# A change to a kernel

A Trainium2 kernel in raw Bass. Each change is traced through the code before it is run; then its result is given, and at the end why.

## The inputs

The reference program's inputs, by name, type and shape:

~~~text
x: float32 [3125, 128]
src: int32 [53125]
dst: int32 [53125]
edge_type_16: int32 [53125]
edge_type_32: int32 [53125]
L0_gnn_self_weight: float32 [128, 128]
L0_gnn_bases: float32 [2, 128, 128]
L0_gnn_base_weights: float32 [16, 2]
L1_gnn_basis: float32 [2, 4, 128, 128]
L1_gnn_comp: float32 [2, 32, 4]
L1_gnn_loop_w: float32 [2, 128, 128]
L1_gnn_bias: float32 [2, 128]
L2_gnn_W: float32 [128, 128]
L2_gnn_b: float32 [128]
L3_gnn_Wq: float32 [128, 128]
L3_gnn_bq: float32 [128]
L3_gnn_Wk: float32 [128, 128]
L3_gnn_bk: float32 [128]
L3_gnn_Wv: float32 [128, 128]
L3_gnn_bv: float32 [128]
~~~

## The kernel

This version passes the check below. Parts that the changes do not touch are left out, as marked.

~~~python
from contextlib import ExitStack
import concourse.bass as bass
from concourse import mybir
F32 = mybir.dt.float32
BF16 = mybir.dt.bfloat16
I32 = mybir.dt.int32
U16 = mybir.dt.uint16
U8 = mybir.dt.uint8
ALU = mybir.AluOpType
ACT = mybir.ActivationFunctionType
AX_X = mybir.AxisListType.X
P = 128
N = 3125
E = 53125
D = 128
NT = 25
NP = NT * P
EC = 416
EP = EC * P
HALF = EC // 2
R16, R32 = 16, 32
HEADS, HD = 8, 16
BLK = 32
FW = 12
F_SRC, F_C0, F_C1, F_C2, F_OK = 0, 1, 3, 7, 11
NCO = F_OK - F_C0
RING = 32
GRP = 8
WRING = 4
SCAP = E + NT + BLK + 3 * RING
DEGS = 64
PAD_DST = 4095
HIST = 64
PIECE = 16
BIG = 3.0e38
LOW = -1.0e30
EPS = 1e-5
C_ID = 0
C_TRIL = C_ID + P
C_TRIU = C_TRIL + P
# ... lines 41 to 43 left out
C_REL = C_I32 + BLK
C_EPS = C_REL + 1
C_ONE = C_EPS + 1
C_NODE = C_ONE + P
C_W = C_NODE + NT
# ... lines 49 to 64 left out
def program(nc, a, out):
    ctx = ExitStack()
    pre = ExitStack()
    def sb(name, shape, dt=F32, stack=ctx):
        return stack.enter_context(nc.sbuf_tensor(name, shape, dt))
    def psum(name, shape, stack=ctx):
        return stack.enter_context(nc.psum_tensor(name, shape, F32))
    def sem(name):
        return ctx.enter_context(nc.semaphore(name))
    def dram(name, shape, dt=F32):
        return nc.dram_tensor(name, shape, dt).ap()
    def bc(ap, axis, n):
        ap = ap.unsqueeze(axis)
        return ap.broadcast_to([*ap.shape[:axis], n, *ap.shape[axis + 1:]])
    with ctx:
# ... lines 80 to 82 left out
        stream_d = [dram(f"stream{i}_d", [P // 2, SCAP, FW]) for i in range(2)]
        h_d = [a["x"]] + [dram(f"h{i}_d", [NP, D]) for i in range(1, 4)]
        kv_d = dram("kv_d", [NP, 2 * D])
        con = sb("con", [P, C_W])
        ident = con[:, C_ID:C_ID + P]
# ... lines 88 to 91 left out
        w_basis = sb("w_basis", [P, 2, 4, D])
        w_loop = sb("w_loop", [P, 2, D])
        w_lin = sb("w_lin", [P, D])
        w_qkv = sb("w_qkv", [P, 3 * D])
        b_rows = sb("b_rows", [1, 6 * D])
        node = sb("node", [P, NT, 4], I32)
        starts = sb("starts", [1, NT + 2], I32)
        X = sb("X", [P, NT, D])
        H = sb("H", [P, NT, D])
        flag = sb("flag", [1, 1], I32)
        deg = node[:, :, 2].bitcast(F32)
        ids = node[:, :, 0]
        s_ww = sem("s_ww")
# ... lines 105 to 134 left out
        other = sb("other", [P, DEGS], F32, pre)
        posf = sb("posf", [P, NT], F32, pre)
        pos = sb("pos", [P, NT], I32, pre)
        nrec = sb("nrec", [P, NT, 4], I32, pre)
        tmax = sb("tmax", [NT, 2], F32, pre)
        srow = sb("srow", [1, 2 * NT], F32, pre)
        zslots = sb("zslots", [P, 3 * RING * FW], F32, pre)
        bcur = sb("bcur", [P, 2], F32, pre)
        bidx = sb("bidx", [P, 1], I32, pre)
        bbuf = sb("bbuf", [P, BLK, FW], F32, pre)
        bmask = sb("bmask", [P, BLK], F32, pre)
        p_hist = psum("p_hist", [HIST, HIST], pre)
        p_small = psum("p_small", [P, 512], pre)
        p_co = psum("p_co", [P, 2, 512], pre)
        V_SUMS, V_ROWS = 7, 9
        def tile_slots(eng, t):
            lo = eng.value_load(starts[0:1, bass.ds(t, 1)], min_val=0, max_val=E + NT)
            hi = eng.value_load(starts[0:1, bass.ds(t + 1, 1)], min_val=1, max_val=E + NT)
            return lo, hi
        block = nc.Block()
        with block:
            @block.sync
            def _(sp):
                sp.dma_start(dst_s[:], a["dst"]).then_inc(s_in, 16)
                sp.dma_start(con[:], a["con"]).then_inc(s_con, 16)
                for i in range(8):
                    if i >= 2:
                        sp.wait_ge(s_typfree, i - 1)
                    for half in range(2):
                        for name, p0, n in (("t16", 0, R16), ("t32", R16, 64 - R16)):
                            m0 = i * (P // 8)
                            s = a[name][m0:m0 + P // 8, half * HALF:(half + 1) * HALF]
                            sp.dma_start(typ[64 * half + p0:64 * half + p0 + n, i % 2, :, :],
                                         s.partition_broadcast(n)).then_inc(s_typ[i % 2], 16)
                sp.dma_start(src_s[:], a["src"]).then_inc(s_w, 16)
                sp.dma_start(wrel[:], a["wrel"]).then_inc(s_w, 16)
                sp.wait_ge(s_v, V_ROWS)
                sp.dma_start(hist_d[0].rearrange("(a b) -> a b", b=HIST), hdeg[:, 0, :]).then_inc(s_hd, 16)
                sp.dma_start(hist_d[1].rearrange("(a b) -> a b", b=HIST), hdeg[:, 2, :]).then_inc(s_hd, 16)
                sp.wait_ge(s_hd, 32)
                sp.dma_start(dn[:, 0, :], hist_d[0, 0:NP].rearrange("(p t) -> p t", t=NT)).then_inc(s_dn, 16)
                sp.dma_start(dn[:, 1, :], hist_d[1, 0:NP].rearrange("(p t) -> p t", t=NT)).then_inc(s_dn, 16)
                sp.wait_ge(s_nd, 16 * NT)
                sp.dma_start(node[:], node_d.rearrange("(t p) w -> p t w", p=P)).then_inc(s_node, 16)
                sp.wait_ge(s_rec, 1)
                sp.dma_start(rec_d[0:EP].rearrange("(p c) w -> p c w", c=EC), rec[:]).then_inc(s_recd, 16)
                sp.dma_start(rec_d[EP:EP + BLK], recpad[:]).then_inc(s_recd, 16)
                sp.wait_ge(s_starts, 1)
                total = sp.value_load(starts[0:1, NT:NT + 1], min_val=NT, max_val=E + NT)
                for i in range(2):
                    sp.dma_start(stream_d[i][:, bass.ds(total, 3 * RING), :],
                                 zslots[64 * i:64 * i + 64].rearrange("p (s w) -> p s w", w=FW)).then_inc(s_bw, 16)
                items = sp.alloc_register("items")
                sp.reg_mov(items, 1)
                with sp.Fori(0, NT) as t:
                    lo, hi = tile_slots(sp, t)
                    with sp.Fori(lo, hi, BLK) as s0:
                        done = sp.snap(items, min_val=1, max_val=E)
                        sp.wait_ge(s_bw, done * 32)
                        sp.nop(nofuse=True)
                        sp.wait_ge(s_bm, done + 1)
                        for i in range(2):
                            sp.dma_start(stream_d[i][:, bass.ds(s0, BLK), :], bbuf[64 * i:64 * i + 64]).then_inc(s_bw, 16)
                        sp.reg_add(items, items, 1)
                done = sp.snap(items, min_val=1, max_val=E)
                sp.wait_ge(s_bw, done * 32)
                sp.nop(nofuse=True)
            @block.vector
            def _(dve):
                count = [0]
                def link(ins):
                    count[0] += 1
                    ins.then_inc(s_v, 1)
                    dve.wait_ge(s_v, count[0])
# ... lines 209 to 267 left out
                with dve.Fori(0, HALF // 16) as i:
                    for half in range(2):
                        dve.wait_ge(s_co, i * 2 + half + 1)
                        c0 = i * 16 + half * 8
                        parts = p_co[:, half, 0:8 * 6 * NCO].rearrange("p (c k f s) -> p c k f s", k=2, f=NCO, s=3)
                        for k in range(2):
                            last = dve.tensor_reduce(rec[:, bass.ds(c0 + k * HALF, 8), F_C0:F_OK], parts[:, :, k],
                                                     AX_X, ALU.add)
                        last.then_inc(s_coused, 1)
                link(dve.memset(tmax[:], 0.0))
                dve.sem_inc(s_rec, 1)
# ... lines 279 to 283 left out
                link(dve.tensor_copy(srow[:, 0:NT], p_small[0:1, 256:256 + NT]))
                link(dve.tensor_tensor_scan(srow[:, NT:2 * NT], zer[0:1, 0:NT], srow[:, 0:NT], 0.0, ALU.add, ALU.add))
                dve.memset(starts[:, 0:1], 0)
                link(dve.tensor_copy(starts[:, 1:NT + 1], srow[:, NT:2 * NT]))
                link(dve.tensor_scalar(starts[:, NT + 1:NT + 2], starts[:, NT:NT + 1], -1.0, None, ALU.add))
                link(dve.tensor_scalar(starts[:, NT + 1:NT + 2], starts[:, NT + 1:NT + 2], -RING, None, ALU.bitwise_and))
                dve.sem_inc(s_starts, 1)
                items = dve.alloc_register("items_v")
                dve.reg_mov(items, 0)
                dve.sem_inc(s_bm, 1)
                base = count[0]
                with dve.Fori(0, NT) as t:
                    lo, hi = tile_slots(dve, t)
                    first = dve.snap(items, min_val=0, max_val=E)
                    dve.wait_ge(s_bm, first + 1)
                    dve.tensor_copy(bcur[:, 0:1], node[:, bass.ds(t, 1), 1])
                    dve.tensor_copy(bcur[:, 1:2], node[:, bass.ds(t, 1), 2].bitcast(F32)).then_inc(s_bi, 1)
                    with dve.Fori(lo, hi, BLK) as s0:
                        it = dve.snap(items, min_val=0, max_val=E)
                        dve.wait_ge(s_bi, it * 3 + t + 1)
                        dve.tensor_scalar(bmask[:], con[:, C_I32:C_I32 + BLK], bcur[:, 1:2], None, ALU.is_lt)
                        dve.tensor_scalar(bidx[:], bcur[:, 0:1], float(EP * FW), None, ALU.min).then_inc(s_bi, 1)
                        dve.wait_ge(s_bi, it * 3 + t + 2)
                        dve.tensor_scalar(bcur[:, 0:1], bcur[:, 0:1], float(BLK * FW), None, ALU.add)
                        dve.tensor_scalar(bcur[:, 1:2], bcur[:, 1:2], -float(BLK), None, ALU.add).then_inc(s_bi, 1)
                        dve.wait_ge(s_bg, it * 16 + 16)
                        dve.tensor_tensor(bbuf[:, :, 1:FW], bbuf[:, :, 1:FW], bc(bmask[:], 2, FW - 1),
                                          ALU.mult).then_inc(s_bi, 1)
                        dve.wait_ge(s_bi, it * 3 + t + 4)
                        dve.sem_inc(s_bm, 1)
                        dve.reg_add(items, items, 1)
            @block.gpsimd
            def _(pool):
                pool.wait_ge(s_pos, 2)
                for t in range(NT):
                    pool.indirect_dma_start(node_d, bass.IndirectOffsetOnAxis(ap=pos[:, t:t + 1], axis=0),
                                            nrec[:, t, :], None).then_inc(s_nd, 16)
                pool.wait_ge(s_recd, 32)
                items = pool.alloc_register("items_p")
                pool.reg_mov(items, 0)
                pool.wait_ge(s_starts, 1)
                with pool.Fori(0, NT) as t:
                    lo, hi = tile_slots(pool, t)
                    with pool.Fori(lo, hi, BLK) as s0:
                        it = pool.snap(items, min_val=0, max_val=E)
                        pool.wait_ge(s_bi, it * 3 + t + 2)
                        pool.wait_ge(s_bw, it * 32 + 32)
                        pool.nop(nofuse=True)
                        pool.indirect_dma_start(bbuf[:].rearrange("p s w -> p (s w)"), None,
                                                rec_d.rearrange("e w -> (e w)").rearrange("(a b) -> a b", b=BLK * FW),
                                                bass.IndirectOffsetOnAxis(ap=bidx[:], axis=1)).then_inc(s_bg, 16)
                        pool.reg_add(items, items, 1)
            @block.tensor
            def _(pe):
                pe.wait_ge(s_z, 1)
                pe.matmul(p_hist[:], zrow[0:1, 0:HIST], zrow[0:1, 0:HIST], start=True, stop=False)
                with pe.Fori(0, EC // PIECE // 2) as i:
                    for half in range(2):
                        pe.wait_ge(s_hi, i * 2 + half + 1)
                        for c in range(PIECE):
                            last = pe.matmul(p_hist[:], ohi[:, half, c, :], olo[:, half, c, :], start=False, stop=False)
                        last.then_inc(s_hused, 1)
                pe.matmul(p_hist[:], zrow[0:1, 0:HIST], zrow[0:1, 0:HIST], start=False, stop=True).then_inc(s_hist, 1)
                pe.wait_ge(s_v, V_SUMS)
                pe.matmul(p_small[0:HIST, 0:1], con[0:HIST, C_TRIL:C_TRIL + HIST], hdeg[:, 1, HIST - 1:HIST],
                          start=True, stop=True)
                pe.matmul(p_small[0:1, 1:2], viol1[:], con[:, C_ONE:C_ONE + 1], start=True, stop=True).then_inc(s_pe, 1)
                pe.wait_ge(s_pos, 1)
                pe.matmul(p_small[:, 64:64 + DEGS], con[:, C_TRIL:C_TRIL + P], cinc[:, 0, :], start=True, stop=False)
                pe.matmul(p_small[:, 64:64 + DEGS], con[:, C_TRIU:C_TRIU + P], cinc[:, 1, :], start=False,
                          stop=True).then_inc(s_pe, 1)
                pe.wait_ge(s_typfree, 8)
                pe.wait_ge(s_oht, 1)
                pe.sem_inc(s_coused, 2)
                with pe.Fori(0, HALF // 16) as i:
                    for half in range(2):
                        pe.wait_ge(s_coused, i * 2 + half + 1)
                        for j in range(8):
                            c = i * 16 + half * 8 + j
                            last = pe.matmul(p_co[:, half, j * 6 * NCO:(j + 1) * 6 * NCO], oht[:, :, bass.ds(c, 1)].rearrange("p m o -> p (m o)"),
                                             wsplit[:].rearrange("p f s -> p (f s)"), start=True, stop=True)
                        last.then_inc(s_co, 1)
                pe.wait_ge(s_node, 16)
                pe.transpose(p_small[0:NT, 128:256], deg, ident).then_inc(s_pe, 1)
                pe.wait_ge(s_pos, 3)
                pe.matmul(p_small[0:1, 256:256 + NT], tmax[:, 1:2], con[0:NT, 0:NT], start=True,
                          stop=True).then_inc(s_pe, 1)
            @block.scalar
            def _(act):
                for w, name in ((w_self, "w_self"), (w_bases, "w_bases"), (w_basis, "w_basis"), (w_loop, "w_loop"),
                                (w_lin, "w_lin"), (w_qkv, "w_qkv"), (b_rows, "b_rows")):
                    act.dma_start(w[:], a[name]).then_inc(s_ww, 16)
                act.wait_ge(s_ww, 16 * 7)
                act.wait_ge(s_node, 16)
                act.wait_ge(s_starts, 1)
# ... lines 379 to 381 left out
def layers(nc, ctx, out, con, zrow, w_self, w_bases, w_basis, w_loop, w_lin, w_qkv, b_rows, node, starts, X, H,
           stream_d, h_d, kv_d, tile_slots):
    def sb(name, shape, dt=F32):
        return ctx.enter_context(nc.sbuf_tensor(name, shape, dt))
    def psum(name, shape):
        return ctx.enter_context(nc.psum_tensor(name, shape, F32))
    def sem(name):
        return ctx.enter_context(nc.semaphore(name))
    def bc(ap, axis, n):
        ap = ap.unsqueeze(axis)
        return ap.broadcast_to([*ap.shape[:axis], n, *ap.shape[axis + 1:]])
    ident = con[:, C_ID:C_ID + P]
    ones_row = con[0:1, C_ONE:C_ONE + P]
    sl = sb("sl", [P, RING, FW])
    G = sb("G", [P, RING, 2 * D])
    W = sb("W", [P, WRING, 4, D])
    agg_s = sb("agg_s", [P, 4 * D])
    x_s = sb("x_s", [P, D])
    tr_s = sb("tr_s", [P, 5 * D])
    y = sb("y", [P, D])
    act_o = sb("act_o", [P, D])
# ... lines 403 to 410 left out
    KV = sb("KV", [P, NT, 2 * D])
    x3_s = sb("x3_s", [P, D])
    x3t_s = sb("x3t_s", [P, D])
    agg = psum("agg", [P, 2, 4 * D])
    tr = psum("tr", [P, 2, 4 * D])
    o = psum("o", [P, 4 * D])
    x3t = psum("x3t", [P, 4 * D])
    qkv = psum("qkv", [P, 4 * D])
    s_sl = [sem(f"s_sl{h}") for h in range(RING // GRP)]
    s_arr = [sem(f"s_arr{k}") for k in range(RING)]
    class Sems:
        def __init__(self, n):
            self.n = n
            self.arrived = sem(f"arrived{n}")
            self.used = sem(f"used{n}")
            self.w_dve, self.w_act = sem(f"w_dve{n}"), sem(f"w_act{n}")
            self.agg_ready = sem(f"agg_ready{n}")
            self.agg_copied = sem(f"agg_copied{n}")
            self.tr_ready, self.tr_copied = sem(f"tr_ready{n}"), sem(f"tr_copied{n}")
            self.o_ready = sem(f"o_ready{n}")
            self.act_o = sem(f"act_o{n}")
            self.ln = sem(f"ln{n}")
            self.std = sem(f"std{n}")
            self.done = sem(f"done{n}")
            self.stored = sem(f"stored{n}")
    def rounds(eng, slots, phases):
        last = max([d for d, _ in phases], default=0)
        def one(r):
# ... lines 439 to 447 left out
        for r in range(NT, NT + last):
            one(r)
    def wait_nth(eng, s, n):
        if not (isinstance(n, int) and n == 0):
            eng.wait_ge(s, n)
    def at(buf, t):
        return buf[:, t, :]
    def load_records(sp, m, used, last):
        def load(s0, half):
            for i in range(2):
                sp.dma_start(sl[64 * i:64 * i + 64, half * GRP:(half + 1) * GRP, :],
                             stream_d[i][:, bass.ds(s0 + half * GRP, GRP), :]).then_inc(s_sl[half], 16)
        def pass_on(s0, half):
            for k in range(half * GRP, (half + 1) * GRP):
                sp.wait_ge(s_arr[k], before + s0 * 16 // RING + 16)
                sp.sem_inc(m.arrived, 1)
        before = (last + RING) * 16 // RING * m.n
        groups = RING // GRP
        for q in range(groups - 1):
            load(0, q)
        with sp.Fori(0, last, RING) as s0:
            for q in range(groups):
                pass_on(s0, q)
                ahead = s0 if q == 0 else s0 + RING
                place = (q - 1) % groups
                for u, steps in used:
                    sp.wait_ge(u, (ahead + (place + 1) * GRP) * steps)
                sp.nop(nofuse=True)
                load(ahead, place)
        pass_on(last, 0)
        for u, steps in used:
            sp.wait_ge(u, (last + RING) * steps)
        sp.nop(nofuse=True)
        load(last, groups - 1)
        for q in range(1, groups):
            pass_on(last, q)
    def gather(pool, m, used, table, width, total):
        before = (last_group(pool) + RING) * 32 // RING * m.n
        with pool.Fori(0, total, RING) as s0:
            for half in range(RING // GRP):
                pool.wait_ge(s_sl[half], before + s0 * 32 // RING + 32)
                for k in range(half * GRP, (half + 1) * GRP):
                    for u, steps in used:
                        pool.wait_ge(u, (s0 + k + 1) * steps)
                    pool.nop(nofuse=True)
                    pool.indirect_dma_start(G[:, k, 0:width], None, table,
                                            bass.IndirectOffsetOnAxis(ap=sl[:, k, 0:1].bitcast(I32), axis=0)
                                            ).then_inc(s_arr[k], 16)
    def total_slots(eng):
        return eng.value_load(starts[0:1, NT:NT + 1], min_val=NT, max_val=E + NT)
    def last_group(eng):
        return eng.value_load(starts[0:1, NT + 1:NT + 2], min_val=0, max_val=E + NT)
    def scatter(pool, m, done, buf, table):
        for t in range(NT):
# ... lines 502 to 505 left out
    def normalise(dve, m, t, write_y):
# ... lines 507 to 511 left out
        dve.nop(nofuse=True)
# ... lines 513 to 515 left out
        dve.wait_ge(m.ln, t * 4 + 7)
        dve.tensor_scalar(at(X, t), y[:], mv[:, 0:1], rstd[:], ALU.subtract, ALU.mult).then_inc(m.done, 1)
    def residual(dve, m, t, write):
        write(at(X, t)).then_inc(m.ln, 1)
        dve.wait_ge(m.ln, t * 2 + 2)
        dve.bn_stats(bn6s[:, t, :], at(X, t)).then_inc(m.ln, 1)
    def normalise_all(dve, m):
        dve.wait_ge(m.ln, NT * 2 + 1)
        for t in range(NT):
            last = dve.bn_aggr(mvs[:, t, :], bn6s[:, t, :])
        last.then_inc(m.ln, 1)
        dve.wait_ge(m.std, 1)
        dve.reciprocal(rstds[:], stds[:]).then_inc(m.ln, 1)
        dve.wait_ge(m.ln, NT * 2 + 3)
        for t in range(NT):
            dve.tensor_scalar(X[:, t, :], X[:, t, :], mvs[:, t, 0:1], rstds[:, t:t + 1], ALU.subtract,
                              ALU.mult).then_inc(m.done, 1)
    def deviation_all(act, m):
        act.wait_ge(m.ln, NT * 2 + 2)
        act.activation(stds[:], mvs[:, :, 1], ACT.Sqrt, bias=con[:, C_EPS:C_EPS + 1], scale=1.0).then_inc(m.std, 1)
    def deviation(act, m, t):
        act.wait_ge(m.ln, t * 4 + 6)
        act.activation(std[:], mv[:, 1:2], ACT.Sqrt, bias=con[:, C_EPS:C_EPS + 1], scale=1.0).then_inc(m.std, 1)
    def sum_layer(n, table, nb, f0, weights, self_term, bias, kind):
        m = Sems(n)
        nd = min(nb, 2)
# ... lines 542 to 649 left out
        if kind == "relu_res":
# ... lines 651 to 658 left out
            def a_x3t(t):
                act = nc.scalar
                act.wait_ge(x3_tr, t + 1)
                wait_nth(act, qkv_ready, t)
                act.activation(x3t_s[:], x3t[:, 0:D], ACT.Copy).then_inc(x3t_copied, 1)
            def a_qkv(t):
                act = nc.scalar
                act.wait_ge(qkv_ready, t + 1)
                act.nop(nofuse=True)
                act.activation(at(H, t), qkv[:, 0:D], ACT.Copy, scale=float(HD) ** -0.5)
                act.activation(at(KV, t), qkv[:, D:3 * D], ACT.Copy).then_inc(kv_done, 1)
            def p_x3(t):
                pe = nc.tensor
                pe.wait_ge(x3_copied, t + 1)
                wait_nth(pe, x3t_copied, t)
                pe.transpose(x3t[:, 0:D], x3_s[:], ident).then_inc(x3_tr, 1)
            def p_qkv(t):
                pe = nc.tensor
                pe.wait_ge(x3t_copied, t + 1)
                wait_nth(pe, kv_done, t)
                pe.matmul(qkv[:, 0:3 * D], x3t_s[:], w_qkv[:], start=True, stop=False)
                pe.matmul(qkv[:, 0:3 * D], ones_row, b_rows[:, 3 * D:6 * D], start=False, stop=True).then_inc(qkv_ready, 1)
        block = nc.Block()
        with block:
            @block.sync
            def _(sp):
                load_records(sp, m, [(m.used, 1)], last_group(sp))
            @block.gpsimd
            def _(pool):
                gather(pool, m, [(m.used, 1)], table, D, total_slots(pool))
                if kind == "relu_res":
                    scatter(pool, m, kv_done, KV, kv_d)
                else:
                    scatter(pool, m, m.done, H if kind == "tanh" else X, h_d[n + 1])
            @block.tensor
            def _(pe):
                pe.sem_inc(m.used, RING)
                phases = [(1, p_transpose(pe)), (2, p_product(pe))]
                if kind == "relu_res":
                    phases += [(4, p_x3), (5, p_qkv)]
                rounds(pe, p_slots(pe), phases)
            @block.vector
            def _(dve):
                dve.sem_inc(m.ln, 1 if kind == "tanh_res" else 3)
                rounds(dve, v_slots(dve), [] if kind == "tanh" else [(3, v_result(dve))])
                if kind == "tanh_res":
                    normalise_all(dve, m)
            @block.scalar
            def _(act):
                act.preload_act_table(ACT.Tanh if kind in ("tanh", "tanh_res") else ACT.Sqrt)
                act.sem_inc(m.agg_copied, 2)
                phases = [(1, a_sums(act)), (2, a_transposed(act)), (3, a_result(act))]
                if kind == "relu_res":
                    phases += [(4, a_x3), (5, a_x3t), (6, a_qkv)]
                rounds(act, a_slots(act) if nb > nd else None, phases)
                if kind == "tanh_res":
                    deviation_all(act, m)
    def block_end(eng, reg, s0, hi):
        eng.reg_alu(reg, s0 + BLK, hi, ALU.min)
        return eng.snap(reg, min_val=1, max_val=E + NT)
    def place(g, s0):
        return (g - s0).with_bounds(min_val=0, max_val=BLK - 1)
    def attention_layer(n):
        m = Sems(n)
        k_step = sem("k_step")
        v_copied = sem("v_copied")
        sm = sem("sm")
        ex_done = sem("ex_done")
        added = sem("added")
        fin = sem("fin")
        STEPS, FINS = 13, 4
        prod = W[:, 0, 0, :]
        PV = W[:, :, 1, :]
        Vb = sb("Vb", [P, BLK, D])
        S = sb("S", [P, BLK, HEADS])
        mask = sb("mask", [P, BLK])
        lim = sb("lim", [P, BLK])
        smax = sb("smax", [P, BLK, HEADS])
        ex = sb("ex", [P, BLK + 1, HEADS])
        pr = sb("pr", [P, BLK + 1, HEADS])
# ... lines 739 to 741 left out
        z = sb("z", [P, HEADS])
        zblk = sb("zblk", [P, HEADS])
        acc = sb("acc", [P, D])
        rest = sb("rest", [P, 1])
        alpha = pr[:, BLK, :]
        heads = lambda ap: ap.rearrange("p (d h) -> p d h", h=HEADS)
        block = nc.Block()
        with block:
            @block.sync
            def _(sp):
                load_records(sp, m, [(k_step, 2), (v_copied, 1)], last_group(sp))
            @block.gpsimd
            def _(pool):
                gather(pool, m, [(k_step, 2), (v_copied, 1)], kv_d, 2 * D, total_slots(pool))
                for t in range(NT):
                    pool.wait_ge(m.done, t + 1)
                    pool.indirect_dma_start(out, bass.IndirectOffsetOnAxis(ap=node[:, t, 0:1], axis=0), X[:, t, :],
                                            None, bounds_check=N - 1, oob_is_err=False).then_inc(m.stored, 16)
                pool.wait_ge(m.stored, 16 * NT)
            @block.tensor
            def _(pe):
                pe.sem_inc(m.used, WRING)
                blocks, end_r = pe.alloc_register("blocks_pe"), pe.alloc_register("end_pe")
                pe.reg_mov(blocks, 0)
                with pe.Fori(0, NT) as t:
                    lo, hi = tile_slots(pe, t)
                    with pe.Fori(lo, hi, BLK) as s0:
                        pe.wait_ge(added, pe.snap(blocks, min_val=0, max_val=E) + 1)
                        end = block_end(pe, end_r, s0, hi)
                        pe.matmul(agg[:, 0, 0:D], zrow[0:1, 0:P], zrow[0:1, 0:D], start=True, stop=False)
                        with pe.Fori(s0, end) as g:
                            pe.wait_ge(m.w_dve, g + 1)
                            pe.matmul(agg[:, 0, 0:D], ident, PV[:, g % WRING, :], start=False,
                                      stop=False).then_inc(m.used, 1)
                        pe.matmul(agg[:, 0, 0:D], zrow[0:1, 0:P], zrow[0:1, 0:D], start=False,
                                  stop=True).then_inc(m.agg_ready, 1)
                        pe.reg_add(blocks, blocks, 1)
            @block.scalar
            def _(act):
                act.preload_act_table(ACT.Exp)
                act.sem_inc(v_copied, RING)
                blocks, end_r = act.alloc_register("blocks_act"), act.alloc_register("end_act")
                act.reg_mov(blocks, 0)
                with act.Fori(0, NT) as t:
                    lo, hi = tile_slots(act, t)
                    with act.Fori(lo, hi, BLK) as s0:
                        end = block_end(act, end_r, s0, hi)
                        act.wait_ge(m.used, s0 + WRING)
                        with act.Fori(s0, end) as g:
                            act.wait_ge(m.arrived, g + 1)
                            act.nop(nofuse=True)
                            act.activation(Vb[:, place(g, s0), :], G[:, g % RING, D:2 * D], ACT.Copy).then_inc(v_copied, 1)
                        b = act.snap(blocks, min_val=0, max_val=E)
                        act.wait_ge(sm, b * STEPS + 7)
                        act.activation(pr[:], ex[:], ACT.Exp).then_inc(ex_done, 1)
                        act.reg_add(blocks, blocks, 1)
                deviation_all(act, m)
            @block.vector
            def _(dve):
                dve.sem_inc(k_step, 2 * RING)
                dve.sem_inc(added, 1)
                dve.sem_inc(m.ln, 1)
                dve.memset(S[:], 0.0).then_inc(m.tr_ready, 1)
                dve.wait_ge(m.tr_ready, 1)
                blocks, end_r = dve.alloc_register("blocks_dve"), dve.alloc_register("end_dve")
                dve.reg_mov(blocks, 0)
                with dve.Fori(0, NT) as t:
                    lo, hi = tile_slots(dve, t)
                    dve.wait_ge(m.ln, t * 2 + 1)
                    dve.memset(mrun[:], LOW)
                    dve.memset(z[:], 0.0)
                    dve.memset(acc[:], 0.0)
                    dve.tensor_copy(rest[:], node[:, bass.ds(t, 1), 2].bitcast(F32)).then_inc(fin, 1)
                    with dve.Fori(lo, hi, BLK) as s0:
                        end = block_end(dve, end_r, s0, hi)
                        with dve.Fori(s0, end) as g:
                            dve.wait_ge(m.arrived, g + 1)
                            dve.wait_ge(k_step, g * 2 + 2 * RING)
                            dve.tensor_tensor(prod, G[:, g % RING, 0:D], at(H, t), ALU.mult).then_inc(k_step, 1)
                            dve.wait_ge(k_step, g * 2 + 2 * RING + 1)
                            dve.nop(nofuse=True)
                            dve.tensor_reduce(S[:, place(g, s0), :], heads(prod).rearrange("p d h -> p h d"), AX_X,
                                              ALU.add).then_inc(k_step, 1)
                        b = dve.snap(blocks, min_val=0, max_val=E)
                        base = b * STEPS
                        dve.wait_ge(fin, t * FINS + 1)
                        dve.wait_ge(added, b + 1)
                        dve.tensor_scalar(mask[:], con[:, C_I32:C_I32 + BLK], rest[:], None, ALU.is_lt).then_inc(sm, 1)
                        dve.wait_ge(sm, base + 1)
                        dve.tensor_scalar(lim[:], mask[:], BIG, LOW, ALU.mult, ALU.add).then_inc(sm, 1)
                        dve.tensor_scalar(rest[:], rest[:], -float(BLK), None, ALU.add).then_inc(sm, 1)
                        dve.wait_ge(sm, base + 3)
                        dve.wait_ge(k_step, end * 2 + 2 * RING)
                        dve.tensor_tensor(smax[:], S[:], bc(lim[:], 2, HEADS), ALU.min).then_inc(sm, 1)
                        dve.wait_ge(sm, base + 4)
                        dve.nop(nofuse=True)
                        dve.tensor_reduce(mblk[:], smax[:].rearrange("p j h -> p h j"), AX_X, ALU.max).then_inc(sm, 1)
                        dve.wait_ge(sm, base + 5)
                        dve.tensor_tensor(mnew[:], mblk[:], mrun[:], ALU.max).then_inc(sm, 1)
                        dve.wait_ge(sm, base + 6)
                        dve.tensor_tensor(ex[:, BLK, :], mrun[:], mnew[:], ALU.subtract)
                        dve.tensor_tensor(ex[:, 0:BLK, :], smax[:], bc(mnew[:], 1, BLK), ALU.subtract).then_inc(sm, 1)
                        dve.wait_ge(ex_done, b + 1)
                        dve.tensor_copy(mrun[:], mnew[:]).then_inc(sm, 1)
                        dve.tensor_tensor(pr[:, 0:BLK, :], pr[:, 0:BLK, :], bc(mask[:], 2, HEADS), ALU.mult).then_inc(sm, 1)
                        dve.tensor_tensor(z[:], z[:], alpha, ALU.mult).then_inc(sm, 1)
                        dve.wait_ge(sm, base + 10)
                        dve.tensor_tensor(heads(acc[:]), heads(acc[:]), bc(alpha, 1, HD), ALU.mult).then_inc(sm, 1)
                        dve.nop(nofuse=True)
                        dve.tensor_reduce(zblk[:], pr[:, 0:BLK, :].rearrange("p j h -> p h j"), AX_X, ALU.add).then_inc(sm, 1)
                        dve.wait_ge(sm, base + 12)
                        dve.tensor_tensor(z[:], z[:], zblk[:], ALU.add).then_inc(sm, 1)
                        with dve.Fori(s0, end) as g:
                            dve.wait_ge(v_copied, g + 1 + RING)
                            dve.wait_ge(m.used, g + 1)
                            dve.tensor_tensor(heads(PV[:, g % WRING, :]), heads(Vb[:, place(g, s0), :]),
                                              bc(pr[:, place(g, s0), :], 1, HD), ALU.mult).then_inc(m.w_dve, 1)
                        dve.wait_ge(m.agg_ready, b + 1)
                        dve.wait_ge(sm, base + 13)
                        dve.tensor_tensor(acc[:], acc[:], agg[:, 0, 0:D], ALU.add).then_inc(added, 1)
                        dve.reg_add(blocks, blocks, 1)
                    b = dve.snap(blocks, min_val=0, max_val=E)
                    dve.wait_ge(added, b + 1)
                    dve.tensor_scalar(z[:], z[:], 1e-30, None, ALU.max).then_inc(fin, 1)
                    dve.wait_ge(fin, t * FINS + 2)
                    dve.reciprocal(z[:], z[:]).then_inc(fin, 1)
                    dve.wait_ge(fin, t * FINS + 3)
                    dve.tensor_tensor(heads(acc[:]), heads(acc[:]), bc(z[:], 1, HD), ALU.mult).then_inc(fin, 1)
                    dve.wait_ge(fin, t * FINS + 4)
                    residual(dve, m, t, lambda x: dve.tensor_tensor(x, acc[:], x, ALU.add))
# ... lines 872 to 874 left out
    with block:
        @block.gpsimd
        def _(pool):
            for t in range(NT):
                pool.indirect_dma_start(X[:, t, :], None, h_d[0],
                                        bass.IndirectOffsetOnAxis(ap=node[:, t, 0:1], axis=0)).then_inc(s_x, 16)
            pool.wait_ge(s_x, 16 * NT)
    sum_layer(0, h_d[0], 2, F_C0, [w_bases[:, b, :] for b in range(2)], w_self[:], None, "res")
    if STOP > 1:
        sum_layer(1, h_d[1], 4, F_C1, [w_basis[:, 0, b, :] for b in range(4)], w_loop[:, 0, :], b_rows[:, 0:D], "tanh")
    if STOP > 2:
        sum_layer(2, h_d[2], 4, F_C2, [w_basis[:, 1, b, :] for b in range(4)], w_loop[:, 1, :], b_rows[:, D:2 * D],
                  "tanh_res")
    if STOP > 3:
        sum_layer(3, h_d[3], 1, F_OK, [w_lin[:]], None, b_rows[:, 2 * D:3 * D], "relu_res")
    if STOP > 4:
        attention_layer(4)
STOP = 9
def layout(i):
    import numpy as np
    f = lambda v: np.ascontiguousarray(np.asarray(v))
    edges = lambda v, fill: np.concatenate([f(v), np.full(EP - E, fill, np.int32)])
    dst = edges(i["dst"], PAD_DST)
    wrel = np.zeros((2, 64, 2, NCO), np.float32)
    for k in range(2):
        wrel[k, :R16, k, 0:2] = f(i["L0_gnn_base_weights"])
        for l in range(2):
            wrel[k, R16:R16 + R32, k, 2 + 4 * l:6 + 4 * l] = f(i["L1_gnn_comp"])[l]
    return {
        "x": np.concatenate([f(i["x"]), np.zeros((NP - N, D), np.float32)]),
        "dst": np.concatenate([dst.reshape(P, EC), np.append(dst[EC::EC], np.int32(PAD_DST))[:, None]], 1),
        "src": edges(i["src"], 0).reshape(P, EC),
        "t16": edges(i["edge_type_16"], 0).reshape(P, EC),
        "t32": edges(i["edge_type_32"], 0).reshape(P, EC),
        "wrel": wrel.reshape(P, 2 * NCO),
        "con": constants(),
        "w_self": f(i["L0_gnn_self_weight"]),
        "w_bases": f(f(i["L0_gnn_bases"]).transpose(1, 0, 2)),
        "w_basis": f(f(i["L1_gnn_basis"]).transpose(2, 0, 1, 3)),
        "w_loop": f(f(i["L1_gnn_loop_w"]).transpose(1, 0, 2)),
        "w_lin": f(f(i["L2_gnn_W"]).T),
        "w_qkv": np.concatenate([f(i[f"L3_gnn_W{c}"]) for c in "qkv"], 1),
        "b_rows": np.concatenate([f(i["L1_gnn_bias"]).reshape(-1), f(i["L2_gnn_b"])]
                                 + [f(i[f"L3_gnn_b{c}"]) for c in "qkv"])[None],
    }
def kernel(**inputs):
# ... lines 921 to 926 left out
    aps = {k[3:]: nc.dram_tensor(k, v.shape, _mybir.dt.from_np(v.dtype), kind="ExternalInput").ap()
           for k, v in arrays.items()}
    out = nc.dram_tensor("out_x", (N, D), _mybir.dt.float32, kind="ExternalOutput").ap()
# ... lines 930 to 933 left out
~~~

## The check

Each version is built for the chip and then run in the instruction-level simulator with its race detector on. The run must end, and the outputs must be finite and agree with the reference within bounds. A version can fail by a data race, a semaphore race, a deadlock, NaN or inf, wrong values, a read of memory that it has not written, or a refusal by the build. The simulator fills memory that was never written with NaN and refuses most reads of bytes that still belong to an earlier tile.

## Change 1, to the kernel above

~~~diff
--- before.py
+++ after.py
@@ -26,6 +26,7 @@
 NCO = F_OK - F_C0
 RING = 32
 GRP = 8
+AHEAD = 8
 WRING = 4
 SCAP = E + NT + BLK + 3 * RING
 DEGS = 64
@@ -95,7 +96,7 @@
         w_qkv = sb("w_qkv", [P, 3 * D])
         b_rows = sb("b_rows", [1, 6 * D])
         node = sb("node", [P, NT, 4], I32)
-        starts = sb("starts", [1, NT + 2], I32)
+        starts = sb("starts", [1, NT + 4], I32)
         X = sb("X", [P, NT, D])
         H = sb("H", [P, NT, D])
         flag = sb("flag", [1, 1], I32)
@@ -138,6 +139,7 @@
         nrec = sb("nrec", [P, NT, 4], I32, pre)
         tmax = sb("tmax", [NT, 2], F32, pre)
         srow = sb("srow", [1, 2 * NT], F32, pre)
+        sint = sb("sint", [1, NT], I32, pre)
         zslots = sb("zslots", [P, 3 * RING * FW], F32, pre)
         bcur = sb("bcur", [P, 2], F32, pre)
         bidx = sb("bidx", [P, 1], I32, pre)
@@ -287,6 +289,13 @@
                 link(dve.tensor_copy(starts[:, 1:NT + 1], srow[:, NT:2 * NT]))
                 link(dve.tensor_scalar(starts[:, NT + 1:NT + 2], starts[:, NT:NT + 1], -1.0, None, ALU.add))
                 link(dve.tensor_scalar(starts[:, NT + 1:NT + 2], starts[:, NT + 1:NT + 2], -RING, None, ALU.bitwise_and))
+                link(dve.tensor_copy(sint[:, 0:NT], srow[:, 0:NT]))
+                link(dve.tensor_scalar(sint[:, 0:NT], sint[:, 0:NT], float(GRP - 1), None, ALU.add))
+                link(dve.tensor_scalar(sint[:, 0:NT], sint[:, 0:NT], GRP.bit_length() - 1, None, ALU.logical_shift_right))
+                link(dve.tensor_copy(srow[:, 0:NT], sint[:, 0:NT]))
+                link(dve.tensor_reduce(srow[:, NT:NT + 1], srow[:, 0:NT], AX_X, ALU.add))
+                link(dve.tensor_copy(starts[:, NT + 2:NT + 3], srow[:, NT:NT + 1]))
+                link(dve.tensor_scalar(starts[:, NT + 3:NT + 4], starts[:, NT + 2:NT + 3], -AHEAD, None, ALU.bitwise_and))
                 dve.sem_inc(s_starts, 1)
                 items = dve.alloc_register("items_v")
                 dve.reg_mov(items, 0)
@@ -392,8 +401,8 @@
         return ap.broadcast_to([*ap.shape[:axis], n, *ap.shape[axis + 1:]])
     ident = con[:, C_ID:C_ID + P]
     ones_row = con[0:1, C_ONE:C_ONE + P]
-    sl = sb("sl", [P, RING, FW])
-    G = sb("G", [P, RING, 2 * D])
+    sl = sb("sl", [P, AHEAD * GRP, FW])
+    G = sb("G", [P, AHEAD * GRP, 2 * D])
     W = sb("W", [P, WRING, 4, D])
     agg_s = sb("agg_s", [P, 4 * D])
     x_s = sb("x_s", [P, D])
@@ -417,7 +426,7 @@
     x3t = psum("x3t", [P, 4 * D])
     qkv = psum("qkv", [P, 4 * D])
     s_sl = [sem(f"s_sl{h}") for h in range(RING // GRP)]
-    s_arr = [sem(f"s_arr{k}") for k in range(RING)]
+    s_arr = [sem(f"s_arr{h}") for h in range(RING // GRP)]
     class Sems:
         def __init__(self, n):
             self.n = n
@@ -458,10 +467,9 @@
                 sp.dma_start(sl[64 * i:64 * i + 64, half * GRP:(half + 1) * GRP, :],
                              stream_d[i][:, bass.ds(s0 + half * GRP, GRP), :]).then_inc(s_sl[half], 16)
         def pass_on(s0, half):
-            for k in range(half * GRP, (half + 1) * GRP):
-                sp.wait_ge(s_arr[k], before + s0 * 16 // RING + 16)
-                sp.sem_inc(m.arrived, 1)
-        before = (last + RING) * 16 // RING * m.n
+            sp.wait_ge(s_arr[half], before + s0 * 16 * GRP // RING + 16 * GRP)
+            sp.sem_inc(m.arrived, GRP)
+        before = (last + RING) * 16 * GRP // RING * m.n
         groups = RING // GRP
         for q in range(groups - 1):
             load(0, q)
@@ -492,7 +500,7 @@
                     pool.nop(nofuse=True)
                     pool.indirect_dma_start(G[:, k, 0:width], None, table,
                                             bass.IndirectOffsetOnAxis(ap=sl[:, k, 0:1].bitcast(I32), axis=0)
-                                            ).then_inc(s_arr[k], 16)
+                                            ).then_inc(s_arr[half], 16)
     def total_slots(eng):
         return eng.value_load(starts[0:1, NT:NT + 1], min_val=NT, max_val=E + NT)
     def last_group(eng):
@@ -717,19 +725,23 @@
         eng.reg_alu(reg, s0 + BLK, hi, ALU.min)
         return eng.snap(reg, min_val=1, max_val=E + NT)
     def place(g, s0):
-        return (g - s0).with_bounds(min_val=0, max_val=BLK - 1)
+        return (g - s0).with_bounds(min_val=0, max_val=BLK - GRP)
     def attention_layer(n):
         m = Sems(n)
+        s_ld = sem("s_ld")
+        loaded = sem("loaded")
+        s_grp = [sem(f"s_grp{q}") for q in range(AHEAD)]
+        grp_in = sem("grp_in")
         k_step = sem("k_step")
-        v_copied = sem("v_copied")
+        v_used = sem("v_used")
+        pv_used = sem("pv_used")
         sm = sem("sm")
         ex_done = sem("ex_done")
         added = sem("added")
         fin = sem("fin")
         STEPS, FINS = 13, 4
-        prod = W[:, 0, 0, :]
-        PV = W[:, :, 1, :]
-        Vb = sb("Vb", [P, BLK, D])
+        prod = sb("prod", [P, GRP, D])
+        PV = W[:].rearrange("p a b d -> p (a b) d").rearrange("p (r s) d -> p r s d", s=GRP)
         S = sb("S", [P, BLK, HEADS])
         mask = sb("mask", [P, BLK])
         lim = sb("lim", [P, BLK])
@@ -745,14 +757,51 @@
         rest = sb("rest", [P, 1])
         alpha = pr[:, BLK, :]
         heads = lambda ap: ap.rearrange("p (d h) -> p d h", h=HEADS)
+        def counter(eng, name):
+            r = eng.alloc_register(name)
+            eng.reg_mov(r, 0)
+            return r, lambda: eng.snap(r, min_val=0, max_val=E)
         block = nc.Block()
         with block:
             @block.sync
             def _(sp):
-                load_records(sp, m, [(k_step, 2), (v_copied, 1)], last_group(sp))
+                r, count = counter(sp, "groups_sp")
+                with sp.Fori(0, NT) as t:
+                    lo, hi = tile_slots(sp, t)
+                    with sp.Fori(lo, hi, GRP) as g:
+                        c = count()
+                        sp.wait_ge(v_used, c + 1)
+                        sp.nop(nofuse=True)
+                        for i in range(2):
+                            sp.dma_start(sl[64 * i:64 * i + 64, bass.ds(c % AHEAD * GRP, GRP), :],
+                                         stream_d[i][:, bass.ds(g, GRP), :]).then_inc(s_ld, 16)
+                        sp.wait_ge(s_ld, c * 32 + 32)
+                        sp.sem_inc(loaded, 1)
+                        sp.reg_add(r, r, 1)
             @block.gpsimd
             def _(pool):
-                gather(pool, m, [(k_step, 2), (v_copied, 1)], kv_d, 2 * D, total_slots(pool))
+                groups = pool.value_load(starts[0:1, NT + 2:NT + 3], min_val=NT, max_val=E + NT)
+                full = pool.value_load(starts[0:1, NT + 3:NT + 4], min_val=AHEAD, max_val=E + NT)
+                def gather_group(c, q):
+                    pool.wait_ge(loaded, c + 1)
+                    for k in range(q * GRP, (q + 1) * GRP):
+                        pool.nop(nofuse=True)
+                        pool.indirect_dma_start(G[:, k, :], None, kv_d,
+                                                bass.IndirectOffsetOnAxis(ap=sl[:, k, 0:1].bitcast(I32), axis=0)
+                                                ).then_inc(s_grp[q], 16)
+                each = 16 * GRP
+                with pool.Fori(0, full, AHEAD) as c0:
+                    for q in range(AHEAD):
+                        gather_group(c0 + q, q)
+                        for landed in range(max(q - 1, 0), q + (q == AHEAD - 1)):
+                            pool.wait_ge(s_grp[landed], c0 * GRP * 16 // AHEAD + each)
+                            pool.sem_inc(grp_in, 1)
+                rounds_done = full * GRP * 16 // AHEAD
+                for q in range(AHEAD - 1):
+                    with pool.Fori(full + q, groups, AHEAD) as c:
+                        gather_group(c, q)
+                        pool.wait_ge(s_grp[q], rounds_done + each)
+                        pool.sem_inc(grp_in, 1)
                 for t in range(NT):
                     pool.wait_ge(m.done, t + 1)
                     pool.indirect_dma_start(out, bass.IndirectOffsetOnAxis(ap=node[:, t, 0:1], axis=0), X[:, t, :],
@@ -760,51 +809,50 @@
                 pool.wait_ge(m.stored, 16 * NT)
             @block.tensor
             def _(pe):
-                pe.sem_inc(m.used, WRING)
-                blocks, end_r = pe.alloc_register("blocks_pe"), pe.alloc_register("end_pe")
-                pe.reg_mov(blocks, 0)
+                pe.sem_inc(pv_used, 2)
+                blocks, nth_block = counter(pe, "blocks_pe")
+                r, count = counter(pe, "groups_pe")
+                end_r = pe.alloc_register("end_pe")
                 with pe.Fori(0, NT) as t:
                     lo, hi = tile_slots(pe, t)
                     with pe.Fori(lo, hi, BLK) as s0:
-                        pe.wait_ge(added, pe.snap(blocks, min_val=0, max_val=E) + 1)
+                        pe.wait_ge(added, nth_block() + 1)
                         end = block_end(pe, end_r, s0, hi)
                         pe.matmul(agg[:, 0, 0:D], zrow[0:1, 0:P], zrow[0:1, 0:D], start=True, stop=False)
-                        with pe.Fori(s0, end) as g:
-                            pe.wait_ge(m.w_dve, g + 1)
-                            pe.matmul(agg[:, 0, 0:D], ident, PV[:, g % WRING, :], start=False,
-                                      stop=False).then_inc(m.used, 1)
+                        with pe.Fori(s0, end, GRP):
+                            c = count()
+                            pe.wait_ge(v_used, c + AHEAD + 1)
+                            for j in range(GRP):
+                                last = pe.matmul(agg[:, 0, 0:D], ident, PV[:, c % 2, j, :], start=False, stop=False)
+                            last.then_inc(pv_used, 1)
+                            pe.reg_add(r, r, 1)
                         pe.matmul(agg[:, 0, 0:D], zrow[0:1, 0:P], zrow[0:1, 0:D], start=False,
                                   stop=True).then_inc(m.agg_ready, 1)
                         pe.reg_add(blocks, blocks, 1)
             @block.scalar
             def _(act):
                 act.preload_act_table(ACT.Exp)
-                act.sem_inc(v_copied, RING)
-                blocks, end_r = act.alloc_register("blocks_act"), act.alloc_register("end_act")
-                act.reg_mov(blocks, 0)
+                blocks, nth_block = counter(act, "blocks_act")
                 with act.Fori(0, NT) as t:
                     lo, hi = tile_slots(act, t)
                     with act.Fori(lo, hi, BLK) as s0:
-                        end = block_end(act, end_r, s0, hi)
-                        act.wait_ge(m.used, s0 + WRING)
-                        with act.Fori(s0, end) as g:
-                            act.wait_ge(m.arrived, g + 1)
-                            act.nop(nofuse=True)
-                            act.activation(Vb[:, place(g, s0), :], G[:, g % RING, D:2 * D], ACT.Copy).then_inc(v_copied, 1)
-                        b = act.snap(blocks, min_val=0, max_val=E)
-                        act.wait_ge(sm, b * STEPS + 7)
+                        act.wait_ge(sm, nth_block() * STEPS + 7)
+                        act.nop(nofuse=True)
                         act.activation(pr[:], ex[:], ACT.Exp).then_inc(ex_done, 1)
                         act.reg_add(blocks, blocks, 1)
                 deviation_all(act, m)
             @block.vector
             def _(dve):
-                dve.sem_inc(k_step, 2 * RING)
+                dve.sem_inc(k_step, 2)
+                dve.sem_inc(v_used, AHEAD)
                 dve.sem_inc(added, 1)
                 dve.sem_inc(m.ln, 1)
                 dve.memset(S[:], 0.0).then_inc(m.tr_ready, 1)
                 dve.wait_ge(m.tr_ready, 1)
-                blocks, end_r = dve.alloc_register("blocks_dve"), dve.alloc_register("end_dve")
-                dve.reg_mov(blocks, 0)
+                blocks, nth_block = counter(dve, "blocks_dve")
+                rk, count_k = counter(dve, "groups_k")
+                rv, count_v = counter(dve, "groups_v")
+                end_r = dve.alloc_register("end_dve")
                 with dve.Fori(0, NT) as t:
                     lo, hi = tile_slots(dve, t)
                     dve.wait_ge(m.ln, t * 2 + 1)
@@ -814,14 +862,18 @@
                     dve.tensor_copy(rest[:], node[:, bass.ds(t, 1), 2].bitcast(F32)).then_inc(fin, 1)
                     with dve.Fori(lo, hi, BLK) as s0:
                         end = block_end(dve, end_r, s0, hi)
-                        with dve.Fori(s0, end) as g:
-                            dve.wait_ge(m.arrived, g + 1)
-                            dve.wait_ge(k_step, g * 2 + 2 * RING)
-                            dve.tensor_tensor(prod, G[:, g % RING, 0:D], at(H, t), ALU.mult).then_inc(k_step, 1)
-                            dve.wait_ge(k_step, g * 2 + 2 * RING + 1)
+                        with dve.Fori(s0, end, GRP) as g:
+                            c = count_k()
+                            dve.wait_ge(grp_in, c + 1)
+                            dve.wait_ge(k_step, c * 2 + 2)
+                            dve.tensor_tensor(prod[:], G[:, bass.ds(c % AHEAD * GRP, GRP), 0:D], bc(at(H, t), 1, GRP),
+                                              ALU.mult).then_inc(k_step, 1)
+                            dve.wait_ge(k_step, c * 2 + 3)
                             dve.nop(nofuse=True)
-                            dve.tensor_reduce(S[:, place(g, s0), :], heads(prod).rearrange("p d h -> p h d"), AX_X,
+                            dve.tensor_reduce(S[:, bass.ds(place(g, s0), GRP), :],
+                                              prod[:].rearrange("p s (d h) -> p s h d", h=HEADS), AX_X,
                                               ALU.add).then_inc(k_step, 1)
+                            dve.reg_add(rk, rk, 1)
                         b = dve.snap(blocks, min_val=0, max_val=E)
                         base = b * STEPS
                         dve.wait_ge(fin, t * FINS + 1)
@@ -831,7 +883,7 @@
                         dve.tensor_scalar(lim[:], mask[:], BIG, LOW, ALU.mult, ALU.add).then_inc(sm, 1)
                         dve.tensor_scalar(rest[:], rest[:], -float(BLK), None, ALU.add).then_inc(sm, 1)
                         dve.wait_ge(sm, base + 3)
-                        dve.wait_ge(k_step, end * 2 + 2 * RING)
+                        dve.wait_ge(k_step, count_k() * 2 + 2)
                         dve.tensor_tensor(smax[:], S[:], bc(lim[:], 2, HEADS), ALU.min).then_inc(sm, 1)
                         dve.wait_ge(sm, base + 4)
                         dve.nop(nofuse=True)
@@ -851,11 +903,16 @@
                         dve.tensor_reduce(zblk[:], pr[:, 0:BLK, :].rearrange("p j h -> p h j"), AX_X, ALU.add).then_inc(sm, 1)
                         dve.wait_ge(sm, base + 12)
                         dve.tensor_tensor(z[:], z[:], zblk[:], ALU.add).then_inc(sm, 1)
-                        with dve.Fori(s0, end) as g:
-                            dve.wait_ge(v_copied, g + 1 + RING)
-                            dve.wait_ge(m.used, g + 1)
-                            dve.tensor_tensor(heads(PV[:, g % WRING, :]), heads(Vb[:, place(g, s0), :]),
-                                              bc(pr[:, place(g, s0), :], 1, HD), ALU.mult).then_inc(m.w_dve, 1)
+                        with dve.Fori(s0, end, GRP) as g:
+                            c = count_v()
+                            dve.wait_ge(pv_used, c + 1)
+                            dve.nop(nofuse=True)
+                            dve.tensor_tensor(PV[:, c % 2].rearrange("p s (d h) -> p s d h", h=HEADS),
+                                              G[:, bass.ds(c % AHEAD * GRP, GRP), D:2 * D].rearrange(
+                                                  "p s (d h) -> p s d h", h=HEADS),
+                                              bc(pr[:, bass.ds(place(g, s0), GRP), :], 2, HD),
+                                              ALU.mult).then_inc(v_used, 1)
+                            dve.reg_add(rv, rv, 1)
                         dve.wait_ge(m.agg_ready, b + 1)
                         dve.wait_ge(sm, base + 13)
                         dve.tensor_tensor(acc[:], acc[:], agg[:, 0, 0:D], ALU.add).then_inc(added, 1)
~~~

### Trace

1. The diff, hunk by hunk.
- `AHEAD = 8` is added, and `starts` grows by two cells.
- `sint` [1, 25] I32 is added. Seven linked DVE operations compute the group total into `starts[NT+2]` and its multiple of 8 into `starts[NT+3]`.
- `sl` and `G` grow from 32 to 64 slots.
- `s_arr` goes from 32 semaphores to 4. `pass_on` waits once per group of 8, and `gather` increments `s_arr[half]`.
- `place` gets an upper bound of 24.
- In attention, `prod` becomes its own [P, 8, D] buffer, `PV` becomes all of `W` as [P, 2, 8, D], and `Vb` goes.
- The SP, Pool, PE and DVE bodies become group based, on `s_ld`, `loaded`, `s_grp`, `grp_in`, `v_used` and `pv_used`.

2. Space. `G` adds 32·256·4 = 32 KiB, `sl` 1.5 KiB and `prod` 4 KiB. `Vb` returns 16 KiB, so the layers grow by 21.5 KiB.
The printed buffers come to about 64 (`G`) + 25 (`KV`) + 25 (`X`, `H`) + 8 (`W`) + 3 (`sl`) KiB, then about 20 KiB of weights and small tiles and about 10 KiB for attention, near 155 KiB. The Trainium skill's SBUF page gives about 208 KiB usable. A few unseen buffers remain, but the margin is wide. The preamble grows by only about 108 bytes.

3. Preamble arithmetic. Does `srow[:, 0:NT]` still hold the tile maxima? The scan wrote only `NT:2*NT`, so it does.
For maxima 5, 20 and 33: adding 7 gives 12, 27 and 40, and shifting right by 3 gives 1, 3 and 5, which are the ceilings of m/8. The reduce overwrites `srow[:, NT:NT+1]`, whose earlier reader (the copy into `starts`) was linked. Every new step is linked and `sem_inc(s_starts, 1)` comes after them, so readers see all cells.
The shift is on int32 in and out with an integer immediate, which the DVE raw-bit mode covers. The values are small, so the fp32 adds are exact. `V_SUMS` and `V_ROWS` name earlier counts, and the added links follow them.
With 25 tiles, each at least one slot by the declared minima, groups ≥ 25 and full ≥ 24, above the declared minimum of 8. The line that floors a tile maximum is not printed.

4. `s_arr` shared by eight gathers. Can a mixture of rounds meet the wait? The wait is `before + s0*4 + 128`. At s0 = 0 in layer 0 that is 128 and at s0 = 32 it is 256; each gather gives 16, so all eight are needed.
The next round's gather of group q needs `s_sl[q]`, which comes from a load issued after `pass_on(s0, q)`: `load(ahead, place)` with place = q-1 follows `pass_on(s0, q)`. For group 3 the load at q = 0 follows the previous round's `pass_on` of 3. So no later increment arrives early.
Across layers `before` is (last+32)·4·n, and one layer gives (last/32+1)·128, the same number. The Trainium skill's DMA page says that only the full count proves landing, and the full count is used.

5. Does the coarser `m.arrived` block anything? A gather of slot k waits `used >= s0+k+1` with 32 given at the start, so it needs slot s0+k-32 consumed, which belongs to an earlier, already passed group. `v_slots` and `a_slots` are left out; a count arriving in eights still satisfies any threshold wait.

6. Group counts in attention. SP runs `Fori(lo, hi, GRP)`; DVE and PE run blocks of 32 with an inner step of 8 to `end`. For a tile of 37 slots, SP has starts 0, 8, 16, 24, 32, while the blocks give 0, 8, 16, 24 and then 32: five each, equal to ceil(37/8). Pool's total is the sum of the same ceilings.

7. SP load and reuse. For c = 0 the wait is `v_used >= 1`, met by the DVE's 8. For c = 8 it is 9, so V of group 0 is finished. For general c, 8+(c-8)+1 = c+1.
That V operation came after group c-8's K read, closed by `wait_ge(k_step, c * 2 + 3)`, and after the gather that read `sl` there, closed by `grp_in`. SP then loads, waits 32 per group on `s_ld` with only its own two DMAs in flight, and raises `loaded`. Pool's write to `G` inherits that order.

8. Pool signalling. At q = 0 the range is empty; q = 1 covers 0; q = 6 covers 5; q = 7 covers 6 and 7. Each of the eight is signalled once, in order.
At c0 = 0 the threshold is 128; at c0 = 8 it is 8·16+128 = 256. Every `s_grp[q]` is waited before its next round is issued. The tail uses full·16+128: with full = 24, 384+128 = 512, three rounds plus one. For groups = 27, q = 0, 1, 2 each run once and q = 3 starts at 27, so it is empty.
The zero-trip form rests on `Fori` testing its bound at entry, as a runtime-bounded loop must; the builder's code is not printed.

9. Is there a deadlock from the lag? Group c-1 is announced after gather c is issued, which needs V of c-8. The block that holds c-1 has at most four groups, so c-8 lies in an earlier block. DVE finishes that block's V before starting the K of c-1. At the end of the full rounds q = 7 flushes, and tail groups flush at once. No cycle exists.

10. K on DVE. For c = 0, `k_step >= 2` is the initial 2; the product makes 3, and the reduce waits for 3 and makes 4. For c = 1 it needs 4. So `prod` is not overwritten early, and after the loop `count_k()*2+2` covers all reduces.
The reduce input is [P, 8, 8, 16], three free dimensions, as in the preamble's reduce of `parts[:, :, k]`. `S` is written at 0, 8, 16 or 24 plus 8, within 32. The previous block's read of `S` ended before `sm` base+4 was passed.

11. Partial groups. A tile of 5 slots loads slots 5 to 7, which belong to the next tile or to the zero pad after `total` (96 slots). Are they harmful? They hold written records with real indices, so K and V are finite. Their slot number is at least the tile maximum, so `is_lt` on `rest` yields 0, `lim` gives LOW, and the mask zeroes `pr`. PE then adds zero rows. The `stream_d` bound g+8 stays under SCAP.

12. V on DVE and PE. `pv_used` starts at 2: c = 0 and 1 pass, and c = 2 needs 3, the last matmul of group 0. PE waits `v_used >= c+9`, exactly V of c, and its matmuls complete in order, so one increment on the last suffices.
`W` holds 4·4 = 16 rows of D, so two halves of 8 fit. The three tensor_tensor operands are [P, 8, 16, 8]; the vector pages name three 3-D patterns, and the SBUF page keeps partitions outside the element steps, so three free dimensions fit. `c % 2`, `c % 8 * 8` and `place` stay within 2, 64 and 33.
`pr` was masked before `sm` base+10 was waited.

13. ACT rewriting `pr`. It waits `sm` b·13+7, which DVE raises only after `agg_ready` of the previous block, hence after all V reads. The `sm` increments per block still number 13. Removed waits (`v_copied`, `m.used`, `m.w_dve`) go with the removed `Vb` and ring accesses.

14. Weighing. No printed line yields a fault. The riskiest new access is the gather into `G` slot c % 8 while DVE may still read it; `sp.wait_ge(v_used, c + 1)` followed by `loaded` closes it. Remaining doubt lies with builder limits such as registers on DVE and the unseen helpers. The forecast is a pass.

Verdict before the run: it passes the check (chance of passing: 77 in 100).

### Result

The version deadlocked.

~~~text
DeadlockException: Deadlock detected!
simulate(): machine quiescent with 5 timeline(s) still parked — deadlock:
  The program has branches, so an instruction said to be still to come may never run.
  Core 0: PL is stuck at I-6501 (EventSemaphore, just before kernel.py:789): loaded (Sem214) is 66 and must be >= 67. Everything found on this core that adds to it has run; SP I-6048 (EventSemaphore, just after kernel.py:776) is the last in program order.
  Core 0: SP is stuck at I-7374 (EventSemaphore): barrier_Pool_Activation_PE_DVE_SP_release (Sem97) is 0 and must be >= 1. PL I-7377 (EventSemaphore) would add 4, but comes 170 instructions after I-6501, where PL is stuck.
  Core 0: DVE is stuck at I-7372 (EventSemaphore, just after kernel.py:539): barrier_Pool_Activation_PE_DVE_SP_release (Sem97) is 0 and must be >= 1. PL I-7377 (EventSemaphore) would add 4, but comes 170 instructions after I-6501, where PL is stuck.
  Core 0: ACT is stuck at I-7368 (EventSemaphore, just after kernel.py:543): barrier_Pool_Activation_PE_DVE_SP_release (Sem97) is 0 and must be >= 1. PL I-7377 (EventSemaphore) would add 4, but comes 170 instructions after I-6501, where PL is stuck.
  Core 0: PE is stuck at I-7370 (EventSemaphore): barrier_Pool_Activation_PE_DVE_SP_release (Sem97) is 0 and must be >= 1. PL I-7377 (EventSemaphore) would add 4, but comes 170 instructions after I-6501, where PL is stuck.
~~~

## Trying a fix

Pool waits for `loaded` to reach 67, that is c = 66, but SP has run out at 66: groups 0 to 65 exist. DVE is parked at the closing barrier, so group 65 was announced. The full-round loop would announce 65 only after issuing gather 66, so Pool is in the tail. There `full` is 64, and q = 2 gives `Fori(66, 66, AHEAD)`: its body ran although its bounds are equal. SP's count and the ceilings of step 3 both give 66, so step 8's belief in an entry test failed. The line at fault is `with pool.Fori(full + q, groups, AHEAD) as c:`. A repair must leave no loop that can be empty. Rounding up to whole rounds, with SP releasing the missing places, does so without a conditional.

~~~diff
--- before.py
+++ after.py
@@ -296,5 +296,6 @@
                 link(dve.tensor_reduce(srow[:, NT:NT + 1], srow[:, 0:NT], AX_X, ALU.add))
                 link(dve.tensor_copy(starts[:, NT + 2:NT + 3], srow[:, NT:NT + 1]))
-                link(dve.tensor_scalar(starts[:, NT + 3:NT + 4], starts[:, NT + 2:NT + 3], -AHEAD, None, ALU.bitwise_and))
+                link(dve.tensor_scalar(starts[:, NT + 3:NT + 4], starts[:, NT + 2:NT + 3], float(AHEAD - 1), None, ALU.add))
+                link(dve.tensor_scalar(starts[:, NT + 3:NT + 4], starts[:, NT + 3:NT + 4], -AHEAD, None, ALU.bitwise_and))
                 dve.sem_inc(s_starts, 1)
                 items = dve.alloc_register("items_v")
@@ -779,7 +780,10 @@
                         sp.sem_inc(loaded, 1)
                         sp.reg_add(r, r, 1)
+                groups = count()
+                for j in range(AHEAD - 1):
+                    sp.wait_ge(v_used, groups + j + 1)
+                    sp.sem_inc(loaded, 1)
             @block.gpsimd
             def _(pool):
-                groups = pool.value_load(starts[0:1, NT + 2:NT + 3], min_val=NT, max_val=E + NT)
                 full = pool.value_load(starts[0:1, NT + 3:NT + 4], min_val=AHEAD, max_val=E + NT)
                 def gather_group(c, q):
@@ -797,10 +801,4 @@
                             pool.wait_ge(s_grp[landed], c0 * GRP * 16 // AHEAD + each)
                             pool.sem_inc(grp_in, 1)
-                rounds_done = full * GRP * 16 // AHEAD
-                for q in range(AHEAD - 1):
-                    with pool.Fori(full + q, groups, AHEAD) as c:
-                        gather_group(c, q)
-                        pool.wait_ge(s_grp[q], rounds_done + each)
-                        pool.sem_inc(grp_in, 1)
                 for t in range(NT):
                     pool.wait_ge(m.done, t + 1)
~~~

With 66 groups `full` becomes 72, and SP releases places 66 to 72, so every Pool wait can be met. Places 66 to 71 regather the valid records left in `sl`, into `G` slots whose V reads `v_used` has closed. Gather 66 needs V of group 58, at least one block before 65, so the lag cannot stall. `grp_in` ends at 72, which only overshoots. The remaining risk is the output stage after Pool's loop, not reached before. Chance of passing: 88 in 100.

The patched version passed the check.

The pass confirms the cure: the last wait can now be met and the output stage completes. It does not prove the total: `groups` from 67 to 72 also rounds to 72. The patched version was not run on a chip. Given up is the announcement of a tail group at once; added, here, are six groups gathered again. "A repair must leave no loop that can be empty" is too strong: a guarded body serves, and `sp.Fori(0, last, RING)` remains, empty for `total` up to 32.

## Why change 1 failed

The deciding rule is that `Fori` enters its body once before testing the bound. It follows from the failing message and from the ceilings in the code; the passing run agrees but does not test it alone.

A chip would hang too (not run): nothing left in the program raises `loaded`, and the Trainium skill's page on debugging hangs lists unsatisfiable semaphore waits as a usual cause.

Before the change, no runtime-bounded `Fori` was empty on this data.

The trace in hindsight. Step 8 went wrong. It called q = 3 empty on the strength of "`Fori` testing its bound at entry, as a runtime-bounded loop must". That was an assumption.

Run with a bottom test, its own numbers give c = 27 and a wait for `loaded` of 28, while SP raises 27. The printed code showed the exposure. Seven tail loops serve a remainder of 0 to 7, so every remainder but 7 leaves at least one of them empty. The earlier runtime loops that are printed did not need an entry test here: they run from `lo` to a larger `hi`, from `s0` to a larger `end`, or to a positive total or `last`. That `hi` exceeds `lo` in every tile rests on a line left out, which floors a tile's maximum.

Step 9's "No cycle exists" holds but does not exclude a wait with no producer. Step 14 inherited the gap: its "No printed line yields a fault" was false, and it ranked the reuse of `G` as riskiest when the tail loop was. The patched version has no tail loop. The counts in steps 6, 7 and 10 stand: all 66 real groups went through.

To carry over. When a change adds a runtime-bounded `Fori` whose start can equal or pass its end, count the waits as if the body runs once anyway, and see whether anything could satisfy them and whether the extra work does harm. Where the extra run is not harmless, for a remainder that may be zero a conditional serves, or a total rounded up to whole rounds with a producer for the added places.
